# A change to a kernel

A Trainium2 kernel in raw Bass. Each change is traced through the code before it is run; then its result is given, and at the end why.

## The inputs

The reference program's inputs, by name, type and shape:

~~~text
x: float32 [32, 64, 512]
ctx_4096: float32 [32, 64, 512]
pos_BxS2: int32 [32, 64]
mask_BxSxS2_ik0: int32 [32, 64, 64]
L0_xattn_Wq: float32 [512, 4096]
L0_xattn_Wk: float32 [512, 1024]
L0_xattn_Wv: float32 [512, 1024]
L0_xattn_Wo: float32 [4096, 512]
L0_ffn_kernel: float32 [512, 512]
L0_ffn_bias: float32 [512]
~~~

## The kernel

This version passes the check below. Parts that the changes do not touch are left out, as marked.

~~~python
from contextlib import ExitStack
import numpy as np
import concourse.bass as bass
from concourse import mybir
F32 = mybir.dt.float32
F32R = mybir.dt.float32r
BF16 = mybir.dt.bfloat16
FP16 = mybir.dt.float16
I32 = mybir.dt.int32
U32 = mybir.dt.uint32
U8 = mybir.dt.uint8
ALU = mybir.AluOpType
ACT = mybir.ActivationFunctionType
AX = mybir.AxisListType
HALVES = 2
GROUPS = 8
CHUNKS = 2
STEPS = HALVES * GROUPS * CHUNKS
PAIRS = 4 * STEPS
HALF = 8 * GROUPS
RING = 2
WO_RING = 6
PROJ = 3
SCALE = float(1.0 / np.sqrt(np.float32(128.0)))
FIRST = -4
END = PAIRS + 13
ROWS = slice(0, 64), slice(64, 128)
X_AT = {-2: 4, -1: 5, 0: 6, 1: 7} | {HALF - 4 + t: 8 + t for t in range(8)}
ROPE_AT = {t: 4 + t for t in range(4)} | {HALF - 4 + t: 8 + t for t in range(8)}
FFN_AT = {HALF + 4 + t: t for t in range(8)} | {PAIRS + 2 + t: 8 + t for t in range(8)}
def is_last(n):
    return n > PAIRS + 1 and n in FFN_AT
def v_tile(n):
    s, t = (n - 3) // 4, (n - 3) % 4
    return (s, t) if 0 <= s < STEPS and (s // 2) % 2 == 0 else None
def v_count(s, t):
    return 4 * (2 * (s // 4) + s % 2) + t + 1
def x_place(T):
    return 16 * (T // 8) + T % 8 // 4, T % 4
def quant_parts(n):
    return [divmod(3 * (n - 10) + r, 17) for r in range(3) if n >= 10 and 3 * (n - 10) + r < 17 * 8]
# ... lines 42 to 58 left out
STREAM = weight_stream()
PLACE = {w[1:]: i for i, w in enumerate(STREAM)}
def streamed(n, early):
    return [i for i, w in enumerate(STREAM) if w[0] == n and (w[1] == "o" and w[3] >= 2) == early]
def lo_on_dve(i):
    _, kind, a, _ = STREAM[i]
    return kind == "c" and a < 2 or kind == "v" and a < 2
def lo_count(i):
    return sum(lo_on_dve(j) == lo_on_dve(i) for j in range(i + 1))
def kind_count(i):
    return sum(STREAM[j][1] == STREAM[i][1] for j in range(i + 1))
# ... lines 70 to 90 left out
BANKS = bank_uses()
BANK = {use: i % PROJ for i, use in enumerate(BANKS)}
BEFORE = {use: BANKS[i - PROJ] if i >= PROJ else None for i, use in enumerate(BANKS)}
def tiles(s):
    return [8 * (s // 16) + 4 * (s % 2) + t for t in range(4)]
def build(nc, x, ctxT, pos, mask, wq, wk, wv, wo, fkT, fbias, table, eye, out):
    ctx = ExitStack()
    with ctx:
        def sb(name, shape, dt):
            return ctx.enter_context(nc.sbuf_tensor(name, shape, dt))
        def pb(name, shape):
            return ctx.enter_context(nc.psum_tensor(name, shape, F32))
        def sem(name):
            return ctx.enter_context(nc.semaphore(name))
        XH, XL = sb("XH", [128, 4, 1024], F32R), sb("XL", [128, 4, 1024], F32R)
        CH, CL = sb("CH", [128, 4, 1024], F32R), sb("CL", [128, 4, 1024], F32R)
        acc = sb("acc", [128, 8, 512], F32)
        COS, SIN = sb("COS", [128, 1024], F32), sb("SIN", [128, 1024], F32)
        qT = sb("qT", [128, 2, 8, 4, 64], F32)
        kT = sb("kT", [128, 2, 512], F32)
        VS, PS = sb("VS", [128, 2, 8, 256], F32R), sb("PS", [128, 2, 256], F32R)
        QH, QL = sb("QH", [128, 4, 4, 128], F32R), sb("QL", [128, 4, 4, 128], F32R)
        KH, KL = sb("KH", [128, 4, 128], F32R), sb("KL", [128, 4, 128], F32R)
        UH, UL = sb("UH", [128, 4, 256], F32R), sb("UL", [128, 4, 256], F32R)
        OH, OL = sb("OH", [128, WO_RING, 512], F32R), sb("OL", [128, WO_RING, 512], F32R)
        raw = sb("raw", [128, RING, 512], F32)
        rawx, rawm = sb("rawx", [128, 512], F32), sb("rawm", [128, 512], F32)
        AH, AL = sb("AH", [128, 2, 4, 128], F32R), sb("AL", [128, 2, 4, 128], F32R)
        t2 = sb("t2", [128, 512], F32)
        PL = sb("PL", [128, 2, 256], F32R)
        sm = sb("sm", [128, 2, 256], F32)
# ... lines 122 to 124 left out
        F = sb("F", [128, 1024], FP16)
        FH, FL = (F[:, 512 * i:512 * i + 512].rearrange("p (k t) -> p k t", k=4) for i in range(2))
# ... lines 127 to 131 left out
        amax, pw = tiny[:, 44:60], tiny[:, 60:76]
        proj = pb("proj", [128, PROJ, 512])
        pS = pb("pS", [128, 512])
        pT = pb("pT", [128, 512])
        pV = pb("pV", [128, 2, 512])
        pO = pb("pO", [128, 512])
        d_pos, d_eye, d_fk = sem("d_pos"), sem("d_eye"), sem("d_fk")
        d_x = [sem(f"d_x{j}") for j in range(8)]
        d_out = [sem(f"d_out{j}") for j in range(8)]
        d_raw = [sem(f"d_raw{j}") for j in range(RING)]
        d_rawx, d_rawm = sem("d_rawx"), sem("d_rawm")
        d_cs = [sem(f"d_cs{j}") for j in range(8)]
        e_xt, e_ct, e_qp, e_kp, e_vp = sem("e_xt"), sem("e_ct"), sem("e_qp"), sem("e_kp"), sem("e_vp")
        e_qk, e_pt, e_pv, e_op = sem("e_qk"), sem("e_pt"), sem("e_pv"), sem("e_op")
        e_ft, e_fm, e_wt = sem("e_ft"), sem("e_fm"), sem("e_wt")
        a_hi, a_xh, a_cs, a_sc, a_ex = sem("a_hi"), sem("a_xh"), sem("a_cs"), sem("a_sc"), sem("a_ex")
        a_ph, a_px, a_ah, a_vh, a_fh, a_w4 = (sem("a_ph"), sem("a_px"), sem("a_ah"), sem("a_vh"), sem("a_fh"),
                                              sem("a_w4"))
        v_const, v_idx, v_stat, v_xn, v_fn = sem("v_const"), sem("v_idx"), sem("v_stat"), sem("v_xn"), sem("v_fn")
        v_lo, v_xl, v_qc, v_qs, v_kc, v_ks = sem("v_lo"), sem("v_xl"), sem("v_qc"), sem("v_qs"), sem("v_kc"), sem("v_ks")
        v_sm, v_mx, v_ri, v_pn, v_pl, v_al = sem("v_sm"), sem("v_mx"), sem("v_ri"), sem("v_pn"), sem("v_pl"), sem("v_al")
        v_vl, v_ac, v_mk, v_fl, v_fa, v_q = sem("v_vl"), sem("v_ac"), sem("v_mk"), sem("v_fl"), sem("v_fa"), sem("v_q")
        g_lo, g_qr, g_kr, g_rs, g_fb = sem("g_lo"), sem("g_qr"), sem("g_kr"), sem("g_rs"), sem("g_fb")
        def freed(use):
            kind, i = use
            return {"x": (v_xl, i + 1), "q": (v_qs, i + 1), "k": (v_ks, i + 1), "v": (v_vl, i + 1),
                    "f": (v_fl, i + 1), "m": (v_fa, i + 1), "w": (a_w4, i + 1)}[kind]
        def lo_made(i):
            return (v_lo if lo_on_dve(i) else g_lo), lo_count(i)
        def weight(kind, a, b):
            k4 = lambda r: r.rearrange("p (k d) -> p k d", k=4)
            g = a % GROUPS
            if kind == "q":
                return QH[:, b], QL[:, b], wq[4 * g + b], k4
            if kind == "k":
                return KH[:, :, :], KL[:, :, :], wk[g], k4
            if kind == "v":
                c = slice(128 * (a % 2), 128 * (a % 2) + 128)
                return UH[:, :, c], UL[:, :, c], wv[g], k4
            if kind == "o":
                r = (4 * a + b) % WO_RING
                return OH[:, r], OL[:, r], wo[4 * g + b], lambda v: v
            c = slice(512 * (a % 2) + 128 * b, 512 * (a % 2) + 128 * b + 128)
            return CH[:, :, c], CL[:, :, c], ctxT[8 * (a // 16) + 4 * (a % 2) + b], k4
        def x_norm(T):
            if T < 4:
                return qT[:, 0].rearrange("p a h t -> p (a h t)")[:, 512 * T:512 * T + 512]
            if T < 6:
                return qT[:, 1].rearrange("p a h t -> p (a h t)")[:, 512 * T - 1024:512 * T - 512]
            return rawx[:, :]
        def x_source(T):
            return acc[:, T, :] if T < 8 else rawx[:, :]
        def cs_rows(T):
            if T < 2:
                return sm[:, T]
            if T < 4:
                return t2[:, 256 * T - 512:256 * T - 256]
            if T < 8:
                return qT[:, 1].rearrange("p a h t -> p (a h t)")[:, 256 * T - 1024:256 * T - 768]
            return F[:, 512 * (T % 2):512 * (T % 2) + 512].bitcast(F32)
        def cs_turned(T):
            where = (pS, pT, pO, pV[:, 0])[T] if T < 4 else pS
            return where[:, 256:512].rearrange("p (k t) -> p k t", k=2)
        def ln_place(T):
            if T is not None and T < 4:
                return amax[:, 2 * T:2 * T + 2], amax[:, 8 + T:9 + T], amax[:, 12 + T:13 + T]
            return mv0, ve0, rs0
# ... lines 199 to 204 left out
        LN = {use: i for i, use in enumerate(ln_order)}
# ... lines 206 to 212 left out
        RAWM = {use: i for i, use in enumerate(rawm_order)}
        RAWM_LOADED, filled = {}, 0
        for use in rawm_order:
            filled += 32 if use[0] == "mask" else 16
            RAWM_LOADED[use] = filled
        def rawm_freed(use):
            i = RAWM[use]
            if not i:
                return None
            kind, j = rawm_order[i - 1]
            return {"mask": (v_mk, j + 1), "fk": (v_q, 20 * j + 20), "bias": (g_fb, j + 1)}[kind]
        def mask_at(n):
            return n - 1 if 0 <= n - 1 < 8 else n - (HALF - 2) + 8 if 0 <= n - (HALF - 2) < 8 else None
        block = ctx.enter_context(nc.Block())
        @block.sync
        def _(sp):
            def load_stream(n, early):
                for i in streamed(n, early):
                    _, kind, a, b = STREAM[i]
                    _, _, src, view = weight(kind, a, b)
                    if i >= RING:
                        s, v = lo_made(i - RING)
                        sp.wait_ge(s, v)
                    sp.dma_start(view(raw[:, i % RING, :]), src).then_inc(d_raw[i % RING], 16)
            def load_bias(f):
                s, v = rawm_freed(("bias", f))
                sp.wait_ge(s, v)
                sp.dma_start(rawm[:, :], fbias).then_inc(d_rawm, 16)
            def store(f):
                sp.wait_ge(v_fa, f + 1)
                sp.dma_start(out[f], acc[:, f % 8, :]).then_inc(d_out[f % 8], 16)
            sp.dma_start(idx.bitcast(I32), pos).then_inc(d_pos, 16)
# ... lines 245 to 249 left out
            for n in range(FIRST, END):
                if is_last(n):
                    load_bias(FFN_AT[n])
                if n in X_AT and X_AT[n] >= 8:
                    T = X_AT[n]
# ... lines 255 to 263 left out
                if m is not None:
                    before = rawm_freed(("mask", m))
                    if before:
                        sp.wait_ge(*before)
                    for i in range(2):
                        sp.dma_start(rawm[64 * i:64 * i + 64, 0:128].rearrange("q (b k) -> q b k", b=2).bitcast(I32),
# ... lines 270 to 291 left out
        @block.tensor
        def _(pe):
            def three(dst, left, right):
                last = len(left) - 1
                for k, ((lh, ll), (rh, rl)) in enumerate(zip(left, right)):
                    pe.matmul(dst, lh, rh, start=k == 0, stop=False)
                    pe.matmul(dst, lh, rl, start=False, stop=False)
                    made = pe.matmul(dst, ll, rh, start=False, stop=k == last)
                return made
            def bank(use):
                before = BEFORE[use]
                if before:
                    s, v = freed(before)
                    pe.wait_ge(s, v)
                return BANK[use]
            def turn(b, src, n):
                for k in range(n):
                    made = pe.transpose(proj[:, b, 128 * k:128 * k + 128], src[:, 128 * k:128 * k + 128], ident[:, :])
                return made
            def turn_x(T):
                b = bank(("x", T))
                pe.wait_ge(v_xn, T + 1)
                turn(b, x_norm(T), 4).then_inc(e_xt, 1)
            def turn_f(f):
                b = bank(("f", f))
                pe.wait_ge(v_fn, f + 1)
                turn(b, rawx, 4).then_inc(e_ft, 1)
            def turn_rope(T):
                v = cs_turned(T)
                pe.wait_ge(d_cs[T % 8], 16 * (T // 8) + 16)
                if T in ROPE_AT.values():
                    n = next(n for n in ROPE_AT if ROPE_AT[n] == T)
                    if n - 5 >= 0:
                        pe.wait_ge(a_sc, n - 4)
                    pe.wait_ge(a_cs, 2 * T)
                for k in range(2):
                    made = pe.transpose(v[:, k], cs_rows(T)[:, 128 * k:128 * k + 128], ident[:, :])
                made.then_inc(e_ct, 1)
            def ffn(f):
                b = bank(("m", f))
                pe.wait_ge(v_fl, f + 1)
                if f == 0:
                    pe.wait_ge(a_w4, 8)
                for k in range(4):
                    pe.matmul(proj[:, b, :], FH[:, k], W4[:, k], start=k == 0, stop=False)
                    made = pe.matmul(proj[:, b, :], FL[:, k], W4[:, k], start=False, stop=k == 3)
                made.then_inc(e_fm, 1)
            def project_q(n):
                s, h = n // 4, n % 4
                b = bank(("q", n))
                c = slice(512 * (s % 2), 512 * (s % 2) + 512)
                pe.wait_ge(*lo_made(PLACE["q", s // 2, h]))
                if h == 0 and s % 16 < 2:
                    pe.wait_ge(v_xl, tiles(s)[3] + 1)
                three(proj[:, b, :], [(QH[:, h, k], QL[:, h, k]) for k in range(4)],
                      [(XH[:, k, c], XL[:, k, c]) for k in range(4)]).then_inc(e_qp, 1)
            def project_k(s):
                b = bank(("k", s))
                c = slice(512 * (s % 2), 512 * (s % 2) + 512)
                pe.wait_ge(*lo_made(PLACE["k", s // 2, 0]))
                if s % 16 < 2:
                    for t in range(4):
                        pe.wait_ge(*lo_made(PLACE["c", s, t]))
                three(proj[:, b, :], [(KH[:, k], KL[:, k]) for k in range(4)],
                      [(CH[:, k, c], CL[:, k, c]) for k in range(4)]).then_inc(e_kp, 1)
            def project_v(s, t):
                j = 4 * (s % 2) + t
                c = slice(128 * j, 128 * j + 128)
                b = bank(("v", v_count(s, t) - 1))
                for G in (s // 2, s // 2 + 1):
                    pe.wait_ge(*lo_made(PLACE["v", G, 0]))
                pe.wait_ge(*lo_made(PLACE["c", s - s % 16 + s % 2, t]))
                three(proj[:, b, 0:256], [(CH[:, k, c], CL[:, k, c]) for k in range(4)],
                      [(UH[:, k, :], UL[:, k, :]) for k in range(4)]).then_inc(e_vp, 1)
            def scores(m):
                s, p = m // 4, m % 4
                pe.wait_ge(g_qr, 4 * s + 4)
                pe.wait_ge(g_kr, s + 1)
                if m:
                    pe.wait_ge(a_sc, m)
                if m + 4 in ROPE_AT:
                    pe.wait_ge(a_cs, 2 * ROPE_AT[m + 4] + 2)
                for hp in range(2):
                    for b in range(2):
                        made = pe.matmul(pS[:, 128 * hp + 64 * b:128 * hp + 64 * b + 64],
                                         qT[:, s % 2, 2 * p + b, 2 * hp:2 * hp + 2, :].rearrange("p h t -> p (h t)"),
                                         kT[:, s % 2, 128 * p + 64 * b:128 * p + 64 * b + 64], start=True, stop=True)
                made.then_inc(e_qk, 1)
            def turn_p(m):
                pe.wait_ge(v_pn, m + 1)
                if m:
                    pe.wait_ge(v_pl, 2 * m)
                for hp in range(2):
                    made = pe.transpose(pT[:, 128 * hp:128 * hp + 128], sm[:, m % 2, 128 * hp:128 * hp + 128],
                                        ident[:, :])
                made.then_inc(e_pt, 1)
            def values(m):
                s, p = m // 4, m % 4
                G = s // 2
# ... lines 391 to 395 left out
                pe.wait_ge(a_px, 2 * m + 2)
                pe.wait_ge(v_vl, v_count(s - 2 * (G % 2), p))
                if m:
                    pe.wait_ge(v_al, m)
                for b in range(2):
                    pe.matmul(pV[:, b, 0:256], VS[:, b, j, c], PS[:, b, :], start=True, stop=False)
                    made = pe.matmul(pV[:, b, 0:256], VS[:, b, j, c], PL[:, b, :], start=False, stop=True)
                made.then_inc(e_pv, 1)
            def project_o(m):
                G = m // 8
# ... lines 406 to 417 left out
                for h in range(4):
                    pe.wait_ge(*lo_made(PLACE["o", G, h]))
                    made = pe.matmul(pO[:, :], AH[:, m % 2, h], OL[:, rs[h]], start=False, stop=h == 3)
                made.then_inc(e_op, 1)
            pe.wait_ge(d_eye, 16)
            for T in range(4):
# ... lines 424 to 462 left out
        def _(act):
            def high(n, early):
                for i in streamed(n, early):
                    _, kind, a, b = STREAM[i]
                    hi, _, _, view = weight(kind, a, b)
                    act.wait_ge(d_raw[i % RING], 16 * (i // RING) + 16)
                    if kind == "q" and a:
                        act.wait_ge(e_qp, 4 * (2 * a - 1) + b + 1)
                    if kind == "k" and a:
                        act.wait_ge(e_kp, 2 * a)
                    if kind == "v" and a - a % 2:
                        act.wait_ge(e_vp, v_count(2 * (a - a % 2) - 3, 3))
                    if kind == "o" and 4 * a + b >= WO_RING:
                        act.wait_ge(e_op, 8 * ((4 * a + b - WO_RING) // 4) + 8)
                    if kind == "c" and a >= 16:
                        act.wait_ge(e_kp, a - 1)
                        act.wait_ge(e_vp, v_count(a - 4, 3))
                    act.copy(hi, view(raw[:, i % RING, :])).then_inc(a_hi, 1)
            def x_high(T):
                s, _ = x_place(T)
                c = slice(128 * (T % 8), 128 * (T % 8) + 128)
                act.wait_ge(e_xt, T + 1)
                if s >= 16:
                    act.wait_ge(e_qp, 4 * (s - 2) + 4)
                act.copy(XH[:, :, c], proj[:, BANK["x", T], :].rearrange("p (k t) -> p k t", k=4)).then_inc(a_xh, 1)
            def f_high(f):
                act.wait_ge(e_ft, f + 1)
                if f:
                    act.wait_ge(e_fm, f)
                else:
                    act.wait_ge(e_ct, 16)
                act.copy(FH[:, :, :], proj[:, BANK["f", f], :].rearrange("p (k t) -> p k t", k=4)).then_inc(a_fh, 1)
            def rope(T):
                s, _ = x_place(T)
                c = slice(128 * (T % 8), 128 * (T % 8) + 128)
                act.wait_ge(e_ct, T + 1)
                if s >= 16:
                    act.wait_ge(v_qs, 4 * (s - 2) + 4)
                    act.wait_ge(v_ks, s - 1)
                act.copy(COS[:, c], cs_turned(T)[:, 0, :]).then_inc(a_cs, 1)
                act.copy(SIN[:, c], cs_turned(T)[:, 1, :]).then_inc(a_cs, 1)
            for T in range(4):
                x_high(T)
                if T == 0:
                    high(FIRST - 1, False)
            for T in range(4):
                rope(T)
            for n in range(FIRST, END):
                m = n - 5
                high(n, True)
                if 0 <= m < PAIRS:
                    act.wait_ge(e_qk, m + 1)
                    if m >= 2:
                        act.wait_ge(e_pt, m - 1)
                    act.mul(sm[:, m % 2, :], pS[:, 0:256], SCALE).then_inc(a_sc, 1)
                if 0 <= m - 1 < PAIRS:
                    act.wait_ge(e_pt, m)
                    if m - 1:
                        act.wait_ge(e_pv, m - 1)
                    for i in range(2):
                        act.copy(PS[ROWS[i], i, :], pT[ROWS[i], 0:256]).then_inc(a_ph, 1)
                    for i in range(2):
                        act.wait_ge(a_ph, 2 * (m - 1) + i + 1)
                        act.copy(PS[ROWS[1 - i], i, :], PS[ROWS[i], i, :].bitcast(F32)).then_inc(a_px, 1)
                if 0 <= m - 2 < PAIRS:
                    act.wait_ge(e_pv, m - 1)
                    if m - 2 >= 2:
                        act.wait_ge(e_op, m - 3)
                    act.copy(AH[:, m % 2].rearrange("p h (b t) -> p b h t", b=2),
                             pV[:, :, 0:256].rearrange("p b (h t) -> p b h t", h=4)).then_inc(a_ah, 1)
                if 0 <= m < PAIRS:
                    v4 = sm[:, m % 2, :].rearrange("p (a k) -> p a k", a=4)
                    act.wait_ge(v_mx, m + 1)
                    if m:
                        act.wait_ge(v_ri, m)
                    for a in range(4):
                        made = act.activation(v4[:, a], v4[:, a], ACT.Exp, bias=nmx[:, a:a + 1],
                                              accum_out=rsum[:, a:a + 1])
                    made.then_inc(a_ex, 1)
                if is_last(n):
                    f_high(FFN_AT[n])
                high(n, False)
                if n in ROPE_AT:
                    rope(ROPE_AT[n])
                if v_tile(n):
                    s, t = v_tile(n)
                    v = v_count(s, t)
                    b = BANK["v", v - 1]
                    act.wait_ge(e_vp, v)
                    if s >= 2:
                        act.wait_ge(e_pv, 4 * (s - 2) + t + 1)
                    for i in range(2):
                        act.copy(VS[ROWS[i], i, 4 * (s % 2) + t, :], proj[ROWS[i], b, 0:256]).then_inc(a_vh, 1)
                for i, c in quant_parts(n):
                    if c == 16:
                        d = slice(128 * (i // 2), 128 * (i // 2) + 128)
                        act.wait_ge(e_wt, i + 1)
                        act.copy(W4[:, 2 * (i % 2):2 * (i % 2) + 2, d],
                                 proj[:, BANK["w", i], 0:256].rearrange("p (k t) -> p k t", k=2)).then_inc(a_w4, 1)
                if n in X_AT:
                    x_high(X_AT[n])
# ... lines 564 to 566 left out
        def _(dve):
            def statistics(kind, i):
                at = LN[kind, i]
                mv, ve, _ = ln_place(i if kind == "x" else None)
                src, factor = (x_source(i), 1.0) if kind == "x" else (acc[:, i % 8, :], 1024.0)
                if kind == "x":
                    if i < 8:
                        dve.wait_ge(d_x[i], 16)
                    else:
                        dve.wait_ge(d_rawx, 16 * (i - 7))
                else:
                    dve.wait_ge(v_ac, HALF * (i // 8) + 56 + i % 8 + 1)
                dve.bn_stats(st6, src).then_inc(v_stat, 1)
                dve.wait_ge(v_stat, 3 * at + 1)
                dve.bn_aggr(mv, st6).then_inc(v_stat, 1)
                dve.wait_ge(v_stat, 3 * at + 2)
                dve.tensor_scalar(ve, mv[:, 1:2], 1e-5, 1.0 / factor ** 2, ALU.add, ALU.mult).then_inc(v_stat, 1)
            def normalise(kind, i):
                at = LN[kind, i]
                mv, _, rs = ln_place(i if kind == "x" else None)
                dve.wait_ge(g_rs, at + 1)
                if kind == "x":
                    if i == 7:
                        dve.wait_ge(e_xt, 7)
                    dve.tensor_scalar(x_norm(i), x_source(i), mv[:, 0:1], rs, ALU.subtract, ALU.mult).then_inc(v_xn, 1)
                    return
                if i % 8 == 0:
                    dve.wait_ge(e_xt, 16)
                if i:
                    dve.wait_ge(e_ft, i)
                dve.tensor_scalar(rawx[:, :], acc[:, i % 8, :], mv[:, 0:1], rs, ALU.subtract, ALU.mult).then_inc(v_fn, 1)
            def x_low(T):
                c = slice(128 * (T % 8), 128 * (T % 8) + 128)
                dve.wait_ge(a_xh, T + 1)
                dve.tensor_tensor(XL[:, :, c], proj[:, BANK["x", T], :].rearrange("p (k t) -> p k t", k=4),
                                  XH[:, :, c].bitcast(F32), ALU.subtract).then_inc(v_xl, 1)
            def f_low(f):
                dve.wait_ge(a_fh, f + 1)
                dve.tensor_tensor(FL[:, :, :], proj[:, BANK["f", f], :].rearrange("p (k t) -> p k t", k=4),
                                  FH[:, :, :], ALU.subtract).then_inc(v_fl, 1)
            def ffn_add(f):
                dve.wait_ge(e_fm, f + 1)
                dve.wait_ge(g_fb, f + 1)
                dve.tensor_tensor(acc[:, f % 8, :], proj[:, BANK["m", f], :], acc[:, f % 8, :],
                                  ALU.add).then_inc(v_fa, 1)
            def rotate(b, dst, j0, c_made, s_made, t2_freed):
                c = slice(512 * j0, 512 * j0 + 512)
                src = proj[:, b, :]
                dve.tensor_tensor(dst, src.rearrange("p (a t) -> p a t", t=64),
                                  COS[:, c].rearrange("p (a t) -> p a t", t=64), ALU.mult).then_inc(c_made, 1)
                if t2_freed:
                    dve.wait_ge(*t2_freed)
                dve.tensor_tensor(t2[0:64, :], src[64:128], SIN[64:128, c], ALU.mult)
                dve.tensor_tensor(t2[64:128, :], src[0:64], SIN[0:64, c], ALU.mult).then_inc(s_made, 1)
            A, B = (F[:, 512 * i:512 * i + 512].bitcast(F32) for i in range(2))
            A3, B3 = (a.rearrange("p (b k) -> p b k", k=32) for a in (A, B))
            AI = A.bitcast(I32)
            g, p = amax[:, 0:8], pw[:, 0:8]
            gi, pi = g.bitcast(I32), p.bitcast(I32)
            def each(a):
                return a.unsqueeze(2).broadcast_to([128, 8, 32])
            def quantise(i, step):
                if step:
                    dve.wait_ge(v_q, 20 * i + step)
                if step == 0:
                    dve.wait_ge(d_fk, 16 * i + 16)
# ... lines 633 to 637 left out
                if step == 3:
                    return dve.scalar_tensor_tensor(g, p, 1.5, g, ALU.mult, ALU.is_lt)
                if step == 4:
                    return dve.tensor_scalar(g, g, 0.25, 0.25, ALU.mult, ALU.add)
                if step == 5:
                    return dve.tensor_tensor(p, p, g, ALU.mult)
                if step == 6:
                    return dve.tensor_scalar(gi, pi, -1.0, float(0x7F000000), ALU.mult, ALU.add)
                if step == 7:
                    return dve.tensor_tensor(A3, A3, each(g), ALU.mult)
                if step == 8:
                    return dve.tensor_scalar(AI, AI, 0x7FFFFFFF, None, ALU.bitwise_and)
                if step == 9:
                    if i:
                        dve.wait_ge(e_wt, i)
                    return dve.tensor_scalar(B, A, 5.0, 2.0, ALU.is_gt, ALU.mult)
                if step in (10, 11):
                    return dve.scalar_tensor_tensor(B, A, (3.5, 2.5)[step - 10], B, ALU.is_gt, ALU.add)
                if step == 12:
                    return dve.tensor_scalar(B, B, 2.0, None, ALU.mult)
                if step in (13, 14, 15, 16):
                    return dve.scalar_tensor_tensor(B, A, (1.75, 1.25, 0.75, 0.25)[step - 13], B, ALU.is_gt, ALU.add)
                if step == 17:
                    return dve.tensor_scalar(p, p, 0.5 / 1024.0, None, ALU.mult)
                if step == 18:
                    return dve.tensor_tensor(A3, B3, each(p), ALU.mult)
                dve.wait_ge(d_rawm, RAWM_LOADED["fk", i])
                return dve.scalar_tensor_tensor(B.bitcast(U32), rawm[:, 0:256].bitcast(U32), 0x80000000,
                                                A.bitcast(U32), ALU.bitwise_and, ALU.bitwise_or)
            PART = [range(0, 1), range(1, 5), range(5, 9)] + [range(k, k + 1) for k in range(9, 20)]
# ... lines 668 to 673 left out
            dve.wait_ge(v_idx, 1)
            dve.tensor_scalar(pw, amax, 0.0, 512.0, ALU.is_lt, ALU.mult).then_inc(v_idx, 1)
            dve.wait_ge(v_idx, 2)
            dve.tensor_tensor(amax, amax, pw, ALU.add).then_inc(v_idx, 1)
# ... lines 678 to 687 left out
            for n in range(FIRST, END):
# ... lines 689 to 703 left out
                if 0 <= n < PAIRS:
                    s, h = n // 4, n % 4
                    dve.wait_ge(e_qp, n + 1)
                    if s >= 2:
                        dve.wait_ge(e_qk, 4 * (s - 2) + 4)
                    if h == 0 and s % 16 < 2:
                        dve.wait_ge(a_cs, 2 * tiles(s)[3] + 2)
                    if s == 0:
                        dve.wait_ge(e_xt, 4)
                    if s == 1:
                        dve.wait_ge(e_xt, 6)
                        dve.wait_ge(e_ct, 8)
                    k_first = n >= 2 and (n - 1) % 4 == 1
                    t2_freed = (g_kr, (n - 1) // 4 + 1) if k_first else (g_qr, n) if n else (e_ct, 4)
                    rotate(BANK["q", n], qT[:, s % 2, :, h, :], s % 2, v_qc, v_qs, t2_freed)
                if 0 <= m < PAIRS:
                    v = sm[:, m % 2, :]
                    j = m % 8
                    dve.wait_ge(a_sc, m + 1)
                    if m % HALF < 8:
                        dve.wait_ge(v_mk, 8 * (m // HALF) + j + 1)
                    if not m:
                        dve.wait_ge(v_const, 4)
                    dve.copy_predicated(v.rearrange("p (h k) -> p h k", h=2),
                                        mk[:, j:j + 1, :].broadcast_to([128, 2, 128]),
                                        neg.unsqueeze(2).broadcast_to([128, 2, 128])).then_inc(v_sm, 1)
                    dve.wait_ge(v_sm, m + 1)
# ... lines 731 to 747 left out
                if 0 <= m < PAIRS:
# ... lines 749 to 751 left out
                    dve.wait_ge(v_ri, m + 1)
                    dve.tensor_tensor(v4, v4, rinv.unsqueeze(2).broadcast_to([128, 4, 64]), ALU.mult).then_inc(v_pn, 1)
                if n - 1 > PAIRS and n - 1 in FFN_AT:
                    ffn_add(FFN_AT[n - 1])
                if is_last(n):
                    f_low(FFN_AT[n])
                for i in streamed(n, False):
                    if lo_on_dve(i):
# ... lines 760 to 762 left out
                        dve.tensor_tensor(lo, view(raw[:, i % RING, :]), hi.bitcast(F32),
                                          ALU.subtract).then_inc(v_lo, 1)
                k = mask_at(n)
                if k is not None:
                    dve.wait_ge(d_rawm, RAWM_LOADED["mask", k])
                    dve.tensor_scalar(mk[:, k % 8, :], rawm[:, 0:128].bitcast(I32), 0.0, None,
                                      ALU.is_equal).then_inc(v_mk, 1)
                if 0 <= n < PAIRS and n % 4 == 1:
                    s = n // 4
                    dve.wait_ge(e_kp, s + 1)
                    if s >= 2:
                        dve.wait_ge(e_qk, 4 * (s - 2) + 4)
                    rotate(BANK["k", s], kT[:, s % 2, :].rearrange("p (a t) -> p a t", t=64), s % 2, v_kc, v_ks,
                           (g_qr, n + 1))
                if v_tile(n):
                    s, t = v_tile(n)
                    v = v_count(s, t)
                    b = BANK["v", v - 1]
                    dve.wait_ge(a_vh, 2 * v)
                    for i in range(2):
                        made = dve.tensor_tensor(VS[ROWS[1 - i], i, 4 * (s % 2) + t, :], proj[ROWS[i], b, 0:256],
                                                 VS[ROWS[i], i, 4 * (s % 2) + t, :].bitcast(F32), ALU.subtract)
                    made.then_inc(v_vl, 1)
                for i, c in quant_parts(n):
                    for step in PART[c] if c < 14 else ():
                        quantise(i, step).then_inc(v_q, 1)
                if n - 1 in FFN_AT and n - 1 < PAIRS:
# ... lines 790 to 795 left out
        def _(pool):
            def inverse(kind, i):
                at = LN[kind, i]
                _, ve, rs = ln_place(i if kind == "x" else None)
                pool.wait_ge(v_stat, 3 * at + 3)
                if not at:
                    pool.wait_ge(v_const, 1)
                pool.tensor_tensor(rs, ve, mhalf, ALU.pow).then_inc(g_rs, 1)
            def low(n, early):
                for i in streamed(n, early):
                    if not lo_on_dve(i):
                        _, kind, a, b = STREAM[i]
                        hi, lo, _, view = weight(kind, a, b)
                        pool.wait_ge(a_hi, i + 1)
                        pool.tensor_tensor(lo, view(raw[:, i % RING, :]), hi.bitcast(F32),
                                           ALU.subtract).then_inc(g_lo, 1)
            def gather(T):
                if T == 0:
                    pool.wait_ge(v_idx, 5)
                if T == 8:
                    pool.wait_ge(e_wt, 8)
                if T >= 10:
                    pool.wait_ge(e_ct, T - 1)
                pool.indirect_dma_start(
                    out=cs_rows(T), out_offset=None, in_=table,
                    in_offset=bass.IndirectOffsetOnAxis(ap=idx[:, T:T + 1].bitcast(U32), axis=0)
                ).then_inc(d_cs[T % 8], 16)
            def add_bias(f):
                pool.wait_ge(v_fn, f + 1)
                pool.wait_ge(d_rawm, RAWM_LOADED["bias", f])
                pool.tensor_tensor(acc[:, f % 8, :], acc[:, f % 8, :], rawm[:, :], ALU.add).then_inc(g_fb, 1)
            def add_turned(dst, c_made, s_made, count, made):
                pool.wait_ge(c_made, count)
                pool.wait_ge(s_made, count)
                pool.tensor_tensor(dst, dst, t2[:, :].rearrange("p (a t) -> p a t", t=64), ALU.add).then_inc(made, 1)
            for T in range(4):
                gather(T)
                inverse("x", T)
            low(FIRST - 1, False)
            for n in range(FIRST, END):
                if is_last(n):
                    inverse("f", FFN_AT[n])
                    add_bias(FFN_AT[n])
                if n in X_AT:
                    inverse("x", X_AT[n])
                if n in FFN_AT and not is_last(n):
                    inverse("f", FFN_AT[n])
                low(n, True)
                if 0 <= n < PAIRS:
                    add_turned(qT[:, n // 4 % 2, :, n % 4, :], v_qc, v_qs, n + 1, g_qr)
                if n in FFN_AT and not is_last(n):
                    add_bias(FFN_AT[n])
                low(n, False)
                if n < 0:
                    gather(n + 8)
                if n == HALF - 5:
                    gather(8)
                    gather(9)
                if n in ROPE_AT and 8 <= ROPE_AT[n] < 14:
                    gather(ROPE_AT[n] + 2)
                if 0 <= n < PAIRS and n % 4 == 1:
                    s = n // 4
                    add_turned(kT[:, s % 2, :].rearrange("p (a t) -> p a t", t=64), v_kc, v_ks, s + 1, g_kr)
def rope_table():
    inv = (np.float32(1.0) / np.float32(10000.0) ** (np.arange(0, 128, 2, dtype=np.float32) / np.float32(128)))
    f = np.arange(512, dtype=np.float32)[:, None] * inv.astype(np.float32)[None, :]
    c, s = np.cos(f), np.sin(f)
    return np.ascontiguousarray(np.concatenate([c, c, s, -s], axis=1).astype(np.float32))
def kernel(x, ctx_4096, pos_BxS2, mask_BxSxS2_ik0, L0_xattn_Wq, L0_xattn_Wk, L0_xattn_Wv, L0_xattn_Wo,
           L0_ffn_kernel, L0_ffn_bias):
    import concourse.bacc as _bacc
    from concourse.bass_utils import run_bass_kernel_spmd as _run
    nc = _bacc.Bacc("TRN2", target_bir_lowering=False, num_devices=1)
    c = np.ascontiguousarray
    wide = lambda w: c(np.asarray(w).reshape(4, 128, -1, 128).transpose(2, 1, 0, 3))
    arrays = {
        "x": c(np.asarray(x).reshape(16, 128, 512)),
        "ctxT": c(np.asarray(ctx_4096).reshape(16, 128, 4, 128).transpose(0, 3, 2, 1)),
        "pos": c(np.asarray(pos_BxS2).reshape(16, 128).T),
        "mask": c(np.asarray(mask_BxSxS2_ik0)),
        "wq": wide(L0_xattn_Wq),
        "wk": wide(L0_xattn_Wk),
        "wv": wide(L0_xattn_Wv),
        "wo": c(np.asarray(L0_xattn_Wo).reshape(32, 128, 512)),
        "fkT": c(np.asarray(L0_ffn_kernel).T.reshape(4, 128, 512)),
        "fbias": c(np.broadcast_to(np.asarray(L0_ffn_bias)[None, :], (128, 512))),
        "table": rope_table(),
        "eye": np.eye(128, dtype=np.float32),
    }
    aps = [nc.dram_tensor(n, a.shape, mybir.dt.from_np(a.dtype), kind="ExternalInput").ap() for n, a in arrays.items()]
    out = nc.dram_tensor("out", (16, 128, 512), F32, kind="ExternalOutput").ap()
    build(nc, *aps, out)
    r = _run(nc, [arrays], core_ids=[0])
    return np.asarray(r.results[0]["out"]).reshape(32, 64, 512)
~~~

## The check

Each version is built for the chip and then run in the instruction-level simulator with its race detector on. The run must end, and the outputs must be finite and agree with the reference within bounds. A version can fail by a data race, a semaphore race, a deadlock, NaN or inf, wrong values, a read of memory that it has not written, or a refusal by the build. The simulator fills memory that was never written with NaN and refuses most reads of bytes that still belong to an earlier tile. The race detector takes semaphore waits and drains, with what follows from them, as order. Queue order serves between TensorE's matmuls and transposes, except in the row-tile case below; on another engine it does not order a compute instruction's write after an earlier compute instruction's read, whatever the distance. It also counts as data races, when nothing orders them, two engines on one PSUM bank and 32-partition quadrant, reads included; two matmuls from different row tiles of one tiling mode into one bank and quadrant; and two Pool instructions in which different Q7 cores both read or both write the same 16 partitions, the cores being counted from each operand's start partition. A wait on an engine's compute instruction covers its earlier compute instructions. Most reads of SBUF or PSUM bytes last written under another tensor's name are refused, padding included.

## Change 1, to the kernel above

~~~diff
--- before.py
+++ after.py
@@ -147,15 +147,17 @@
         a_hi, a_xh, a_cs, a_sc, a_ex = sem("a_hi"), sem("a_xh"), sem("a_cs"), sem("a_sc"), sem("a_ex")
         a_ph, a_px, a_ah, a_vh, a_fh, a_w4 = (sem("a_ph"), sem("a_px"), sem("a_ah"), sem("a_vh"), sem("a_fh"),
                                               sem("a_w4"))
+        a_qx, a_kx = sem("a_qx"), sem("a_kx")
         v_const, v_idx, v_stat, v_xn, v_fn = sem("v_const"), sem("v_idx"), sem("v_stat"), sem("v_xn"), sem("v_fn")
-        v_lo, v_xl, v_qc, v_qs, v_kc, v_ks = sem("v_lo"), sem("v_xl"), sem("v_qc"), sem("v_qs"), sem("v_kc"), sem("v_ks")
+        v_lo, v_xl, v_qc, v_kc = sem("v_lo"), sem("v_xl"), sem("v_qc"), sem("v_kc")
         v_sm, v_mx, v_ri, v_pn, v_pl, v_al = sem("v_sm"), sem("v_mx"), sem("v_ri"), sem("v_pn"), sem("v_pl"), sem("v_al")
         v_vl, v_ac, v_mk, v_fl, v_fa, v_q = sem("v_vl"), sem("v_ac"), sem("v_mk"), sem("v_fl"), sem("v_fa"), sem("v_q")
-        g_lo, g_qr, g_kr, g_rs, g_fb = sem("g_lo"), sem("g_qr"), sem("g_kr"), sem("g_rs"), sem("g_fb")
+        g_lo, g_rs, g_fb = sem("g_lo"), sem("g_rs"), sem("g_fb")
+        g_qs, g_ks, g_qr, g_kr = sem("g_qs"), sem("g_ks"), sem("g_qr"), sem("g_kr")
         def freed(use):
             kind, i = use
-            return {"x": (v_xl, i + 1), "q": (v_qs, i + 1), "k": (v_ks, i + 1), "v": (v_vl, i + 1),
-                    "f": (v_fl, i + 1), "m": (v_fa, i + 1), "w": (a_w4, i + 1)}[kind]
+            return [(s, i + 1) for s in {"x": (v_xl,), "q": (a_qx, v_qc), "k": (a_kx, v_kc), "v": (v_vl,),
+                                         "f": (v_fl,), "m": (v_fa,), "w": (a_w4,)}[kind]]
         def lo_made(i):
             return (v_lo if lo_on_dve(i) else g_lo), lo_count(i)
         def weight(kind, a, b):
@@ -301,8 +303,8 @@
             def bank(use):
                 before = BEFORE[use]
                 if before:
-                    s, v = freed(before)
-                    pe.wait_ge(s, v)
+                    for s, v in freed(before):
+                        pe.wait_ge(s, v)
                 return BANK[use]
             def turn(b, src, n):
                 for k in range(n):
@@ -497,10 +499,15 @@
                 c = slice(128 * (T % 8), 128 * (T % 8) + 128)
                 act.wait_ge(e_ct, T + 1)
                 if s >= 16:
-                    act.wait_ge(v_qs, 4 * (s - 2) + 4)
-                    act.wait_ge(v_ks, s - 1)
+                    act.wait_ge(v_qc, 4 * (s - 2) + 4)
+                    act.wait_ge(v_kc, s - 1)
+                    act.wait_ge(g_qs, 4 * (s - 2) + 4)
+                    act.wait_ge(g_ks, s - 1)
                 act.copy(COS[:, c], cs_turned(T)[:, 0, :]).then_inc(a_cs, 1)
                 act.copy(SIN[:, c], cs_turned(T)[:, 1, :]).then_inc(a_cs, 1)
+            def exchange(b, made):
+                act.copy(t2[0:64, :], proj[64:128, b, :])
+                act.copy(t2[64:128, :], proj[0:64, b, :]).then_inc(made, 1)
             for T in range(4):
                 x_high(T)
                 if T == 0:
@@ -515,6 +522,15 @@
                     if m >= 2:
                         act.wait_ge(e_pt, m - 1)
                     act.mul(sm[:, m % 2, :], pS[:, 0:256], SCALE).then_inc(a_sc, 1)
+                if 0 <= n < PAIRS:
+                    act.wait_ge(e_qp, n + 1)
+                    if n:
+                        act.wait_ge(g_qr, n)
+                    else:
+                        act.wait_ge(e_ct, 4)
+                    if n >= 2 and (n - 1) % 4 == 1:
+                        act.wait_ge(g_kr, (n - 1) // 4 + 1)
+                    exchange(BANK["q", n], a_qx)
                 if 0 <= m - 1 < PAIRS:
                     act.wait_ge(e_pt, m)
                     if m - 1:
@@ -544,6 +560,11 @@
                 high(n, False)
                 if n in ROPE_AT:
                     rope(ROPE_AT[n])
+                if 0 <= n < PAIRS and n % 4 == 1:
+                    s = n // 4
+                    act.wait_ge(e_kp, s + 1)
+                    act.wait_ge(g_qr, n + 1)
+                    exchange(BANK["k", s], a_kx)
                 if v_tile(n):
                     s, t = v_tile(n)
                     v = v_count(s, t)
@@ -609,15 +630,10 @@
                 dve.wait_ge(g_fb, f + 1)
                 dve.tensor_tensor(acc[:, f % 8, :], proj[:, BANK["m", f], :], acc[:, f % 8, :],
                                   ALU.add).then_inc(v_fa, 1)
-            def rotate(b, dst, j0, c_made, s_made, t2_freed):
+            def times_cos(b, dst, j0):
                 c = slice(512 * j0, 512 * j0 + 512)
-                src = proj[:, b, :]
-                dve.tensor_tensor(dst, src.rearrange("p (a t) -> p a t", t=64),
-                                  COS[:, c].rearrange("p (a t) -> p a t", t=64), ALU.mult).then_inc(c_made, 1)
-                if t2_freed:
-                    dve.wait_ge(*t2_freed)
-                dve.tensor_tensor(t2[0:64, :], src[64:128], SIN[64:128, c], ALU.mult)
-                dve.tensor_tensor(t2[64:128, :], src[0:64], SIN[0:64, c], ALU.mult).then_inc(s_made, 1)
+                return dve.tensor_tensor(dst, proj[:, b, :].rearrange("p (a t) -> p a t", t=64),
+                                         COS[:, c].rearrange("p (a t) -> p a t", t=64), ALU.mult)
             A, B = (F[:, 512 * i:512 * i + 512].bitcast(F32) for i in range(2))
             A3, B3 = (a.rearrange("p (b k) -> p b k", k=32) for a in (A, B))
             AI = A.bitcast(I32)
@@ -713,9 +729,7 @@
                     if s == 1:
                         dve.wait_ge(e_xt, 6)
                         dve.wait_ge(e_ct, 8)
-                    k_first = n >= 2 and (n - 1) % 4 == 1
-                    t2_freed = (g_kr, (n - 1) // 4 + 1) if k_first else (g_qr, n) if n else (e_ct, 4)
-                    rotate(BANK["q", n], qT[:, s % 2, :, h, :], s % 2, v_qc, v_qs, t2_freed)
+                    times_cos(BANK["q", n], qT[:, s % 2, :, h, :], s % 2).then_inc(v_qc, 1)
                 if 0 <= m < PAIRS:
                     v = sm[:, m % 2, :]
                     j = m % 8
@@ -772,8 +786,8 @@
                     dve.wait_ge(e_kp, s + 1)
                     if s >= 2:
                         dve.wait_ge(e_qk, 4 * (s - 2) + 4)
-                    rotate(BANK["k", s], kT[:, s % 2, :].rearrange("p (a t) -> p a t", t=64), s % 2, v_kc, v_ks,
-                           (g_qr, n + 1))
+                    times_cos(BANK["k", s], kT[:, s % 2, :].rearrange("p (a t) -> p a t", t=64),
+                              s % 2).then_inc(v_kc, 1)
                 if v_tile(n):
                     s, t = v_tile(n)
                     v = v_count(s, t)
@@ -824,9 +838,12 @@
                 pool.wait_ge(v_fn, f + 1)
                 pool.wait_ge(d_rawm, RAWM_LOADED["bias", f])
                 pool.tensor_tensor(acc[:, f % 8, :], acc[:, f % 8, :], rawm[:, :], ALU.add).then_inc(g_fb, 1)
-            def add_turned(dst, c_made, s_made, count, made):
+            def times_sin(j0, exchanged, count, made):
+                pool.wait_ge(exchanged, count)
+                pool.tensor_tensor(t2[:, :], t2[:, :], SIN[:, 512 * j0:512 * j0 + 512], ALU.mult).then_inc(made, 1)
+            def add_turned(dst, s_made, c_made, count, made):
+                pool.wait_ge(s_made, count)
                 pool.wait_ge(c_made, count)
-                pool.wait_ge(s_made, count)
                 pool.tensor_tensor(dst, dst, t2[:, :].rearrange("p (a t) -> p a t", t=64), ALU.add).then_inc(made, 1)
             for T in range(4):
                 gather(T)
@@ -842,7 +859,11 @@
                     inverse("f", FFN_AT[n])
                 low(n, True)
                 if 0 <= n < PAIRS:
-                    add_turned(qT[:, n // 4 % 2, :, n % 4, :], v_qc, v_qs, n + 1, g_qr)
+                    s, h = n // 4, n % 4
+                    if h == 0 and s % 16 < 2:
+                        pool.wait_ge(a_cs, 2 * tiles(s)[3] + 2)
+                    times_sin(s % 2, a_qx, n + 1, g_qs)
+                    add_turned(qT[:, s % 2, :, h, :], g_qs, v_qc, n + 1, g_qr)
                 if n in FFN_AT and not is_last(n):
                     add_bias(FFN_AT[n])
                 low(n, False)
@@ -855,12 +876,13 @@
                     gather(ROPE_AT[n] + 2)
                 if 0 <= n < PAIRS and n % 4 == 1:
                     s = n // 4
-                    add_turned(kT[:, s % 2, :].rearrange("p (a t) -> p a t", t=64), v_kc, v_ks, s + 1, g_kr)
+                    times_sin(s % 2, a_kx, s + 1, g_ks)
+                    add_turned(kT[:, s % 2, :].rearrange("p (a t) -> p a t", t=64), g_ks, v_kc, s + 1, g_kr)
 def rope_table():
     inv = (np.float32(1.0) / np.float32(10000.0) ** (np.arange(0, 128, 2, dtype=np.float32) / np.float32(128)))
     f = np.arange(512, dtype=np.float32)[:, None] * inv.astype(np.float32)[None, :]
     c, s = np.cos(f), np.sin(f)
-    return np.ascontiguousarray(np.concatenate([c, c, s, -s], axis=1).astype(np.float32))
+    return np.ascontiguousarray(np.concatenate([c, c, -s, s], axis=1).astype(np.float32))
 def kernel(x, ctx_4096, pos_BxS2, mask_BxSxS2_ik0, L0_xattn_Wq, L0_xattn_Wk, L0_xattn_Wv, L0_xattn_Wo,
            L0_ffn_kernel, L0_ffn_bias):
     import concourse.bacc as _bacc
~~~

### Trace

1. The diff, hunk by hunk.
- Semaphores: `a_qx`, `a_kx`, `g_qs`, `g_ks` added; `v_qs`, `v_ks` removed. `freed` returns a list: "q" gives `a_qx`, `v_qc`; "k" gives `a_kx`, `v_kc`.
- `bank`: waits on every pair in that list before reusing a `proj` bank.
- `rope` (ScalarE): for `s >= 16` waits on `v_qc`, `v_kc`, `g_qs`, `g_ks` before writing `COS`, `SIN`. New `exchange` copies `proj[64:128, b]` to `t2[0:64]` and `proj[0:64, b]` to `t2[64:128]`.
- ScalarE loop, q: waits `e_qp`, `g_qr` or `e_ct`, `g_kr`; then `exchange(BANK["q", n], a_qx)`.
- ScalarE loop, k: waits `e_kp`, `g_qr`; then `exchange(BANK["k", s], a_kx)`.
- `rotate` becomes `times_cos`: only the cosine product of `proj[:, b, :]`; the `t2` writes and the `t2_freed` wait leave VectorE.
- VectorE q call: `times_cos(...)` increments `v_qc`.
- VectorE k call: `times_cos(...)` increments `v_kc`.
- Pool: new `times_sin` multiplies `t2` by `SIN` in place; `add_turned` swaps two arguments.
- Pool q loop: `a_cs` wait, `times_sin` (`g_qs`), `add_turned`.
- Pool k loop: `times_sin` (`g_ks`), `add_turned`.
- `rope_table`: sine halves become `-s, s`.

2. Values. Before, `t2[0:64] = src[64:128] * SIN[64:128]`, and `SIN[64:128]` held `-s`; `t2[64:128] = src[0:64] * SIN[0:64]` with `+s`. After, `t2[0:64]` holds `src[64:128]` and meets `SIN[0:64]`, now `-s`; `t2[64:128]` holds `src[0:64]` and meets `SIN[64:128]`, now `+s`. The products are the same numbers, so the sign flip matches the move.

3. Operands. `exchange` is a ScalarE read of PSUM into SBUF, fp32, 64 partitions by 512, with a partition shift of 64; the PSUM access table allows the ScalarE read. `times_sin` has `t2` and `SIN` in SBUF, both from partition 0, all 128 partitions, so each Q7 core stays on its own 16 partitions and no PSUM operand reaches Pool. Semaphores grow by two net, to about 70. No buffer is added.

4. Who reads the q bank? The writer is `project_q(n)`, with `.then_inc(e_qp, 1)` on the last matmul. Two readers follow:
- ScalarE: `act.wait_ge(e_qp, n + 1)`, then `act.copy(t2[0:64, :], proj[64:128, b, :])` and the second copy.
- VectorE: `dve.wait_ge(e_qp, n + 1)`, then `times_cos(BANK["q", n], ...)`, reading `proj[:, b, :]`, quadrants 0 to 3.
Both use `b = BANK["q", n]`. ScalarE's first copy touches quadrants 2 and 3, its second quadrants 0 and 1. VectorE covers all four, so each copy shares bank and quadrant with the cosine product.

5. Does anything order the two for n = 0? VectorE's waits are `e_qp >= 1`, `a_cs >= 2 * tiles(0)[3] + 2 = 8`, and `e_xt >= 4`. `a_cs` reaches 8 in the prologue `for T in range(4): rope(T)`, before ScalarE enters the loop, so it does not cover `exchange`. No VectorE line waits on `a_qx`. ScalarE's waits are `e_qp >= 1` and `e_ct >= 4`, both TensorE counts. `high(0, True)` ahead of it waits only on DMA and TensorE counts, and `m = -5` skips the score block. No ScalarE line waits on `v_qc` before n reaches the second half. `e_qp >= 1` precedes both readers, so nothing ScalarE learns through it can follow `times_cos(0)`.

6. An indirect order through earlier queue entries? VectorE lines 689 to 703 are left out, and so are `bank_uses` and `weight_stream`; they are not guessed at. The printed lines give ScalarE's path to `exchange(0)` completely, and it holds no wait that follows `times_cos(0)`. In the printed VectorE lines the ScalarE counts waited on before the q block of n = 0 come from trips below 0 or the prologue. The diff adds no link in either direction. The Trainium skill, PSUM — Partial Sum Buffer, states that ScalarE and VectorE on one bank and quadrant collide even when both only read, and the check counts that pair as a data race. The suspicion stands at n = 0.

7. Later trips. For n = 1 ScalarE waits `g_qr >= 1`, which follows `add_turned(0)` and through it `v_qc >= 1`. That orders `exchange(1)` after `times_cos(0)`, one trip too early to separate it from `times_cos(1)`. For n = 64 the wait is `g_qr >= 64`, for n = 127 `g_qr >= 127`; each covers `v_qc` up to n, while the competing read raises it to n + 1. ScalarE never sits behind the read of the same trip.

8. The k bank, s = 0, n = 1. ScalarE waits `e_kp >= 1` and `g_qr >= 2`; the latter follows the q cosine product of n = 1, which VectorE issues before the k product. VectorE waits `e_kp >= 1` and reads `proj[:, BANK["k", 0], :]`. Neither `a_kx` nor `v_kc` is waited on by the other reader. The same unordered pair appears on the k bank.

9. Bank release. `freed(("q", i))` yields `a_qx >= i + 1` and `v_qc >= i + 1`. `a_qx` sits on the second copy, and the check lets a wait cover the first. TensorE therefore overwrites the bank only after both readers.

10. `t2`. At n = 0 it still serves `cs_rows(2)` and `cs_rows(3)`, read by the transposes; `e_ct >= 4` closes that. For n = 1, `g_qr >= 1` frees it from `add_turned(0)`. For n = 2, (2 − 1) % 4 = 1 adds `g_kr >= 1`, after the k addition of n = 1. At n = 126 it is `g_kr >= 32`, the last k. The k exchange waits `g_qr >= n + 1`. On Pool, `times_sin` waits `a_qx >= n + 1`, and `add_turned` waits `g_qs >= n + 1` for the same-engine read after write, then `v_qc`. Every removed `t2_freed` wait has moved with the write.

11. `SIN` and `COS`. Pool's first read waits `a_cs >= 8` for s = 0, 16 for s = 1, 24 for s = 16, 32 for s = 17. The overwrite in `rope(8)` at n = 60: `x_place(8)` gives s = 16, so waits are `v_qc`, `g_qs >= 60` and `v_kc`, `g_ks >= 15`, the last uses of columns 0 to 511 by s = 14. `rope(12)` at n = 64 has s = 17, waiting for 64 and 16. All are produced at trips up to 63, whose exchanges ScalarE has already issued.

12. Deadlock. At n = 1 ScalarE's k exchange needs `g_qr >= 2`; Pool needs `a_qx >= 2`, issued earlier in that trip. Pool's `low(n, True)` needs `a_hi` from `high(n, True)`, which precedes the exchange. For s = 1, Pool at n = 4 needs `a_cs >= 16` from `rope(7)` at n = 3. TensorE's loop order is left out, so a cycle through `a_qx` in `bank` cannot be excluded, but none shows in the printed lines.

13. Weighing. Values, operands, `t2`, `SIN` and bank release close. The two readers of the q bank at n = 0 have no order on any schedule, and this comes before the k pair at n = 1 and before any possible cycle. The forecast is a data race, a PSUM bank conflict between `exchange` on ScalarE and `times_cos` on VectorE in `proj`.

Verdict before the run: it fails with a data race (chance of passing: 3 in 100).

### Result

The version failed with a data race.

~~~text
PsumBankConflict: PSUM bank conflict (core 0): DVE READ(proj) and the earlier Activation READ(proj) both use PSUM bank 0, partitions 64-95, and nothing orders them: the earlier instruction is Activation instruction #21 and engine DVE is only synchronized with Activation instructions through #20.
Prior Instruction I-8888 : ACT TensorCopy wait:S[e_ct]>=4 out=[dt.float32@t2_set:[[512, 64], [1, 512]]] in=[dt.float32@proj_set+98304:[[1536, 64], [1, 512]]] 
Current Instruction I-13112 : DVE TensorTensor wait:S[e_xt]>=4 out=[dt.float32@qT_set:[[4096, 128], [256, 8], [1, 64]]] in=[dt.float32@proj_set:[[1536, 128], [1, 512]], dt.float32@COS_set:[[1024, 128], [1, 512]]] op=AluOpType.mult  update:S[v_qc]++1
~~~

## Trying a fix

Steps 4 and 5 hold this fault: offset 98304 = 64 * 1536 marks `exchange(0)`'s first copy, Activation #21, unordered with `times_cos`. Step 8 finds the k pair. VectorE needs `a_qx` before the q product; ScalarE, already past its trip's `rope`, needs `v_kc` before the k copies.

~~~diff
--- before.py
+++ after.py
@@ -565,4 +565,5 @@
                     act.wait_ge(e_kp, s + 1)
                     act.wait_ge(g_qr, n + 1)
+                    act.wait_ge(v_kc, s + 1)
                     exchange(BANK["k", s], a_kx)
                 if v_tile(n):
@@ -730,4 +731,5 @@
                         dve.wait_ge(e_xt, 6)
                         dve.wait_ge(e_ct, 8)
+                    dve.wait_ge(a_qx, n + 1)
                     times_cos(BANK["q", n], qT[:, s % 2, :, h, :], s % 2).then_inc(v_qc, 1)
                 if 0 <= m < PAIRS:
~~~

Each bank now has one reader after the other. The `a_qx` wait needs little beyond `g_qr`, `g_kr` and `a_sc`, which VectorE awaited near there before the change. The k exchange holds back `v_tile` and `x_high` on ScalarE until the k product; a cycle through left-out VectorE or TensorE lines is the main risk, though none shows in the printed lines. A second race hidden by the first is less likely. Chance of passing: 86 in 100.

The patched version passed the check.

The run confirms that the two waits remove the reported conflict and let the program finish with right values; the patched version was not run on a chip. It cures the fault, on the k bank too, though no run tested the k hunk alone. It gives up the overlap of cosine product and exchange: q copies come first, and for k the product does. The cycle feared in the forecast did not appear.

## Why change 1 failed

The deciding rule comes from the Trainium skill, PSUM — Partial Sum Buffer: two engines on one bank and quadrant at once collide, reads included. A matmul's count that both readers await puts neither behind the other. Before the change only VectorE's `rotate` read a q or k product from these banks. By that page a chip would be harmed where the reads overlap: error status 1004 and mostly wrong data (not run on a chip).

The trace in hindsight. Steps 4 and 5 decided it, and their finding holds. Two side remarks are wrong, and neither bears on the forecast. Step 3 says about 70 semaphores, but the printed names come to 84. Step 5 says that no ScalarE line waits on `v_qc` before the second half, but `rope(8)` does so at n = 60, as step 11 has it. Step 6 left VectorE's unprinted lines open; the message settles them for this pair. The k pair of step 8 was not reached by the failing run; the patched version orders it with `act.wait_ge(v_kc, s + 1)`. Step 12 rested on TensorE's left-out loop order. The cycle doubt is not settled by the failing version's own run, which stopped at the conflict; the patched version ran to the end in the simulator.

To carry over. When a change moves part of a PSUM evacuation to a second engine, check that, wherever the two touch the same bank and quadrant, one is ordered after the other for the same trip, by a wait on its semaphore or on a count that follows from it. A shared wait on the matmul's count orders neither reader against the other.
